# A change to a kernel

A Trainium2 kernel in raw Bass. Each change is traced through the code before it is run; then its result is given, and at the end why.

## The inputs

From the reference program:

~~~python
kernel_name = 'mk_adj_preln_d4_adj_64_060e91'
~~~

The reference program's inputs, by name, type and shape:

~~~text
x: float32 [4096, 64]
adj: float32 [4096, 4096]
L0_gnn_W: float32 [64, 64]
L0_gnn_b: float32 [64]
L0_gnn_scale: float32 []
L0_gnn_Wq: float32 [64, 64]
L0_gnn_bq: float32 [64]
L0_gnn_scale_q: float32 []
L0_gnn_Wk: float32 [64, 64]
L0_gnn_bk: float32 [64]
L0_gnn_scale_k: float32 []
L0_gnn_att_bias: float32 []
L0_gnn_att_scale: float32 []
L1_gnn_weight: float32 [64, 64]
L1_gnn_bias: float32 [64]
L2_gnn_t: float32 [1]
L3_gnn_W: float32 [64, 128]
~~~

## The kernel

This version passes the check below. Parts that the changes do not touch are left out, as marked.

~~~python
from contextlib import ExitStack
import concourse.bass as bass
from concourse import mybir
F32 = mybir.dt.float32
F16 = mybir.dt.float16
BF16 = mybir.dt.bfloat16
F8 = mybir.dt.float8e4
I32 = mybir.dt.int32
I16 = mybir.dt.int16
ALU = mybir.AluOpType
ACT = mybir.ActivationFunctionType
AX = mybir.AxisListType
P = 128
LO = 2.0 ** 11
CUT = 100
BIAS = 127
EPS = 1e-5
TINY = 1e-8
FLT_MAX = 3.4028235e38
RSQRT_SEED = float(0x5F3759DF)
NC_ = P + 2 * 64 + 2
def gnn_program(nc, x_in, adj_in, w0_in, wqk_in, scalars_in, w1_in, w3h_in, w3n_in, consts_in, rank_in, out):
    N, D = x_in.shape
    T = N // P
    CH = 512
    CT = CH // P
    C = N // CH
    HALF = T // 2
    assert D == 64 and T == 32 and C == 8
    ctx = ExitStack()
    with ctx:
        def sb(name, shape, dt):
            return ctx.enter_context(nc.sbuf_tensor(name, shape, dt))
        def sem(name):
            return ctx.enter_context(nc.semaphore(name))
        adj8 = sb("adj8", [P, C, T, CH], F8)
        x = sb("x", [P, T, D], F32)
        feat = sb("feat", [P, T, D], F32)
        keys = sb("keys", [P, 2, N], F16)
        queries = sb("queries", [P, N], F16)
# ... lines 41 to 55 left out
        ident16 = sb("ident16", [P, P], F16)
        rank_w = sb("rank_w", [P, P], BF16)
        carry_w = sb("carry_w", [P, P], BF16)
        st = sb("st", [P, 6, HALF], F32)
        stlq = sb("stlq", [P, 6 * 2 * 16], F32)
        stp = sb("stp", [P, 6, CT], F32)
# ... lines 62 to 65 left out
        GT = HALF
        QT = 8
        turned = scratch[:, 0:4096].rearrange("p (r n) -> p r n", r=2)
        pair_rows = [scratch[:, at:at + 5 * D // 2 * QT].bitcast(F16).rearrange("p (t w) -> p t w", t=QT)
                     for at in (4096, 0)]
        rank_f32 = scratch[:, 4096:4352]
        stl = scratch[:, 5376:5568].rearrange("p (k t) -> p k t", k=6)
        stq = stlq[:, :].rearrange("p (k r t) -> p k r t", k=6, r=2)
        pairs_a = scratch[:, 0:2048].bitcast(F16).rearrange("p (t w) -> p t w", t=T)
        sums = scratch[:, 2048:4096].rearrange("p (r n) -> p r n", r=4)
        ysb = scratch[:, 4096:5120].rearrange("p (r t d) -> p r t d", r=4, t=CT)
        tmp_p = scratch[:, 5120:5632].rearrange("p (r t d) -> p r t d", r=2, t=CT)
        pairs_b = queries[:, :].rearrange("p (t w) -> p t w", t=T)
        rdeg = keys[:, :, :].rearrange("p a n -> p (a n)").bitcast(F32)
        att_bytes = att[:, :, :].rearrange("p r n -> p (r n)")
        NW = 8
        weights = att_bytes[:, 0:NW * CH // 2].bitcast(BF16).rearrange("p (r n) -> p r n", r=NW)
        weight_bits = att_bytes[:, 0:NW * CH // 2].bitcast(I16).rearrange("p (r n) -> p r n", r=NW)
        squares = att_bytes.rearrange("p (r n) -> p r n", r=3)
        qk_rows = squares[:, 2, :].rearrange("p (t w) -> p t w", t=QT)
        tmp_v = att_bytes[:, 2048:2560].rearrange("p (r t d) -> p r t d", r=2, t=CT)
        h_turned = att_bytes[:, 0:2 * CH].rearrange("p (r n) -> p r n", r=2)
        ps = ctx.enter_context(nc.psum_tensor("ps", [P, 8, CH], F32))
        ps_flat = ps[:, :, :].rearrange("p b n -> p (b n)")
        ps16 = ps_flat.bitcast(F16).rearrange("p (b n) -> p b n", b=8)
        x_loaded = [sem(f"x_loaded{g}") for g in range(2)]
        small_loaded = sem("small_loaded")
        scal_loaded = sem("scal_loaded")
        consts_loaded = sem("consts_loaded")
        warmed = sem("warmed")
        adj_loaded = [[sem(f"adj_loaded{c}_{h}") for h in range(2)] for c in range(C)]
        consts_cast = sem("consts_cast")
        ones_set = sem("ones_set")
# ... lines 99 to 108 left out
        qk_factor_pool = sem("qk_factor_pool")
        qk_rows_ready = sem("qk_rows_ready")
        high_ready = sem("high_ready")
        ln_centred = sem("ln_centred")
        h_ready = sem("h_ready")
# ... lines 114 to 123 left out
        pairs_turned = sem("pairs_turned")
        pairs_stored = sem("pairs_stored")
        z_ready = sem("z_ready")
        sig_ready = sem("sig_ready")
        att_ready = sem("att_ready")
        att_used = sem("att_used")
        y_copied = [sem(f"y_copied{l}") for l in range(4)]
# ... lines 131 to 136 left out
        sum_ready = {l: sem(f"sum_ready{l}") for l in (2, 3)}
        sum_copied = [sem(f"sum_copied{l}") for l in range(4)]
        count_ready = sem("count_ready")
        deg_read = sem("deg_read")
        deg_ready = sem("deg_ready")
        y_ready = [sem(f"y_ready{l}") for l in range(4)]
        h3_turned_ps = sem("h3_turned_ps")
        h3_turned_sb = sem("h3_turned_sb")
        out_ready = sem("out_ready")
        out_stored = sem("out_stored")
        def chunk_tiles(c):
            return slice(c * CT, (c + 1) * CT)
        L0_CHUNKS = list(range(C))[::-1]
        STEPS = T // 2
        L0 = [(c, (k + STEPS // 2) % STEPS) for c in L0_CHUNKS for k in range(STEPS)]
        ROUND = C // 2
        L1 = [(r, b, r * ROUND + q) for r in range(2) for b in range(T)[::-1] for q in range(ROUND)]
        OPEN = 6
        QK_POOL = [1, 3]
        BY_DVE = {0: [], 1: [4, 5, 6], 2: [0, 1, 3, 4, 6, 7]}
        BY_POOL = {0: L0_CHUNKS, 1: [0, 1, 2, 3, 7], 2: [2, 5]}
        def wait_updated(eng, layer, chunks):
            for by, done in ((BY_DVE[layer], node_dve[layer]), (BY_POOL[layer], node_pool[layer])):
                last = max([by.index(c) + 1 for c in chunks if c in by], default=0)
                if last:
                    eng.wait_ge(done, last)
        def chain(eng, counter):
            n = [0]
            def do(ins):
                n[0] += 1
                ins.then_inc(counter, 1)
                eng.wait_ge(counter, n[0])
            return do
        def rsqrt(eng, do, y, v, t, vh):
            do(eng.tensor_scalar(y.bitcast(I32), v.bitcast(I32), -0.5, RSQRT_SEED, ALU.mult, ALU.add))
            do(eng.tensor_scalar(vh, v, -0.5, 1.0, ALU.mult, ALU.mult))
            for _ in range(3):
                do(eng.tensor_tensor(t, y, y, ALU.mult))
                do(eng.tensor_tensor(t, t, vh, ALU.mult))
                if eng is gpsimd:
                    do(eng.tensor_scalar(t, t, 1.0, 1.5, ALU.mult, ALU.add))
                    do(eng.tensor_tensor(y, y, t, ALU.mult))
                else:
                    do(eng.scalar_tensor_tensor(y, t, 1.5, y, ALU.add, ALU.mult))
        def lorentz_factor(eng, do, S, scale_times, done):
            scale_times(eng, do, S)
            do(eng.tensor_tensor(S[2], S[0], S[0], ALU.mult))
            do(eng.tensor_scalar(S[2], S[2], 1.0, -1.0, ALU.mult, ALU.add))
            do(eng.tensor_scalar(S[1], S[1], FLT_MAX, TINY, ALU.min, ALU.max))
            do(eng.tensor_tensor(S[1], S[1], S[2], ALU.mult))
            rsqrt(eng, do, S[3], S[1], S[4], S[5])
            eng.tensor_tensor(S[3], S[3], S[2], ALU.mult).then_inc(done, 1)
        def feature_times(eng, do, S):
            do(eng.tensor_scalar(S[0], S[0], exps[:, 0:1], 1.1, ALU.mult, ALU.add))
        def qk_times(eng, do, S):
            times = S[0].rearrange("p (t s) -> p t s", s=2)
            do(eng.tensor_tensor(times, times, exps[:, 1:3].unsqueeze(1).to_broadcast([P, QT, 2]), ALU.mult))
            do(eng.tensor_scalar(S[0], S[0], 1.0, 1.1, ALU.mult, ALU.add))
        def qk_stats(u):
            return [stq[:, k, u % 2, :] for k in range(6)]
        def row_sum(eng, do, total, v, work):
            if eng is not gpsimd:
                do(eng.tensor_reduce(total, v, AX.X, ALU.add))
                return
            width = D // 2
            do(eng.tensor_tensor(work[:, :, 0:width], v[:, :, 0:width], v[:, :, width:D], ALU.add))
            while width > 2:
                width //= 2
                do(eng.tensor_tensor(work[:, :, 0:width], work[:, :, 0:width], work[:, :, width:2 * width], ALU.add))
            do(eng.tensor_tensor(total, work[:, :, 0], work[:, :, 1], ALU.add))
        def spread(v, n):
            return v.unsqueeze(2).to_broadcast([P, v.shape[1], n])
        def node_update(eng, do, layer, c, y, s, tmp, pairs, done):
            on_dve = eng is not gpsimd
            tiles = chunk_tiles(c)
            X, H = x[:, tiles, :], feat[:, tiles, :]
# ... lines 213 to 248 left out
            if on_dve:
                do(eng.scalar_tensor_tensor(h, a, 0.0, spread(s[:, 2], D), ALU.max, ALU.mult))
            else:
                do(eng.tensor_scalar(a, a, FLT_MAX, 0.0, ALU.min, ALU.max))
                do(eng.tensor_tensor(h, a, spread(s[:, 2], D), ALU.mult))
            hi, lo = pairs[:, tiles, 0:D], pairs[:, tiles, D:2 * D]
            do(eng.tensor_scalar(hi, h, 1.0, 1.0, ALU.mult, ALU.mult))
            do(eng.tensor_tensor(a, h, hi, ALU.subtract))
            if layer == 0:
                do(eng.tensor_tensor(X, X, scal[:, 5:5 + D].unsqueeze(1).to_broadcast([P, CT, D]), ALU.add))
            eng.tensor_scalar(lo, a, LO, 1.0, ALU.mult, ALU.mult).then_inc(done, 1)
            eng.wait_ge(done, (BY_DVE if on_dve else BY_POOL)[layer].index(c) + 1)
        gpsimd = nc.gpsimd
        block = ctx.enter_context(nc.Block())
        @block.sync
        def _(sp):
            xr = x_in.rearrange("(t p) d -> p t d", p=P)
            for g in (1, 0):
                sp.dma_start(x[:, g * GT:(g + 1) * GT, :], xr[:, g * GT:(g + 1) * GT, :]).then_inc(x_loaded[g], 16)
            for dst, src in ((w0, w0_in), (wqk, wqk_in), (rank_f32, rank_in), (c1, w1_in),
                             (w3h, w3h_in), (c3, w3n_in)):
                sp.dma_start(dst[:, :], src).then_inc(small_loaded, 16)
            outr = out.rearrange("(t p) d -> p t d", p=P)
            for c in range(C):
                sp.wait_ge(out_ready, c + 1)
                sp.dma_start(outr[:, chunk_tiles(c), :], x[:, chunk_tiles(c), :]).then_inc(out_stored, 16)
            sp.wait_ge(out_stored, 16 * C)
        @block.gpsimd
        def _(pool):
            for c in L0_CHUNKS:
                for h in (1, 0):
                    dst = adj8[:, c, h * HALF:(h + 1) * HALF, :].rearrange("p b n -> p (b n)")
                    src = adj_in[:, c, h * HALF * CH:(h + 1) * HALF * CH]
                    pool.dma_start(dst, src, max_dma_last_dim=2048).then_inc(adj_loaded[c][h], 16)
            assert pool is gpsimd
            do = chain(pool, pool_step)
            pool.wait_ge(exps_ready, 1)
            for u in QK_POOL:
                pool.wait_ge(qk_summed, u + 1)
                lorentz_factor(pool, do, qk_stats(u), qk_times, qk_factor_pool)
            pool.wait_ge(pairs_stored, 3 * T // QT)
            for layer, pairs in ((0, pairs_a), (1, pairs_b), (2, pairs_a)):
                for c in BY_POOL[layer]:
                    n = L0_CHUNKS.index(c) if layer == 0 else c
                    pool.wait_ge(y_copied[layer], n + 1)
                    node_update(pool, do, layer, c, ysb[:, n % 4], stp, tmp_p, pairs, node_pool[layer])
        @block.scalar
        def _(act):
            act.dma_start(scal_row[:, :], scalars_in).then_inc(scal_loaded, 16)
            act.dma_start(consts[:, :], consts_in).then_inc(consts_loaded, 16)
            act.wait_ge(scal_spread, 1)
            act.activation(scal[:, :], ps[:, 7, 0:5 + D], ACT.Copy).then_inc(scal_copied, 1)
            act.wait_ge(scal_copied, 1)
            act.activation(exps[:, :], scal[:, 0:3], ACT.Exp).then_inc(exps_ready, 1)
            act.wait_ge(exps_ready, 1)
            act.activation(warm[:, :], scal[:, 0:1], ACT.Sigmoid).then_inc(warmed, 1)
            for g in range(2):
                act.wait_ge(ln_centred, g + 1)
                for q in range(2):
                    tiles = slice((1 - g) * GT + q * QT, (1 - g) * GT + (q + 1) * QT)
                    act.activation(squares[:, g, q * QT * D:(q + 1) * QT * D].rearrange("p (t d) -> p t d", d=D),
                                   feat[:, tiles, :], ACT.Square).then_inc(ln_squares, 1)
            def turned_to_sb(u, ps_sem, sb_sem):
                act.wait_ge(ps_sem, u + 1)
                act.activation(turned[0:D, u // 2, (u % 2) * QT * P:(u % 2 + 1) * QT * P],
                               ps_flat[0:D, (u % 2) * QT * P:(u % 2 + 1) * QT * P], ACT.Copy).then_inc(sb_sem, 1)
            def lorentz_inputs(view, sq, times, ready, n, acted):
                act.wait_ge(ready, n + 1)
                act.activation(times, view[..., 0], ACT.Sigmoid).then_inc(acted, 1)
                act.activation(sq, view, ACT.Square).then_inc(acted, 1)
            def feat_inputs(g):
                lin = ps_flat[:, (4 + 2 * g) * CH:(6 + 2 * g) * CH].rearrange("p (t d) -> p t d", d=D)
                lorentz_inputs(lin, squares[:, (2 + g) % 3, :].rearrange("p (t d) -> p t d", d=D),
                               stl[:, 0, g * GT:(g + 1) * GT], lin_ready, 2 * g + 1, lin_acted)
            def qk_inputs(u):
                if u >= 2:
                    act.wait_ge(qk_rows_ready, u - 1)
                lin = ps_flat[:, (4 + 2 * (u % 2)) * CH:(6 + 2 * (u % 2)) * CH]
                lorentz_inputs(lin.rearrange("p (t s d) -> p t s d", s=2, d=D),
                               squares[:, (u + 1) % 2, :].rearrange("p (t s d) -> p t s d", s=2, d=D),
                               stq[:, 0, u % 2, :].rearrange("p (t s) -> p t s", s=2),
                               qk_ready, u, qk_acted)
            def high_halves(u):
                act.wait_ge(qk_rows_ready, u + 1)
                if u >= 2:
                    act.wait_ge(pairs_turned, 3 * (u - 1))
                rows = pair_rows[u % 2]
                act.activation(rows[:, :, D:2 * D], qk_rows[:, :, D:2 * D], ACT.Copy).then_inc(high_ready, 1)
                act.activation(rows[:, :, 3 * D:4 * D], qk_rows[:, :, 0:D], ACT.Copy).then_inc(high_ready, 1)
            def store_pairs(u):
                tiles = (1 - u // 2) * GT + u % 2 * QT
                cols = slice(tiles * P, (tiles + QT) * P)
                for m, dst in enumerate((keys[:, 0, cols], keys[:, 1, cols], queries[:, cols])):
                    act.wait_ge(pairs_turned, 3 * u + m + 1)
                    act.activation(dst, ps16[:, m, :], ACT.Copy).then_inc(pairs_stored, 1)
            for u in range(2):
                turned_to_sb(u, h_turned_ps, h_turned_sb)
            feat_inputs(0)
            for u in range(2, 4):
                turned_to_sb(u, h_turned_ps, h_turned_sb)
            feat_inputs(1)
            for u in range(2):
                turned_to_sb(u, f_turned_ps, f_turned_sb)
            qk_inputs(0)
            for u in range(2, 4):
                turned_to_sb(u, f_turned_ps, f_turned_sb)
            qk_inputs(1)
            high_halves(0)
            qk_inputs(2)
            high_halves(1)
            store_pairs(0)
            qk_inputs(3)
            store_pairs(1)
            for u in (2, 3):
                high_halves(u)
                store_pairs(u)
            act.wait_ge(z_params, 1)
            for n in range(len(L0) + 5):
                if n < len(L0):
                    act.wait_ge(z_ready, n + 1)
                    z = ps[:, 2 * (n % 3):2 * (n % 3) + 2, :]
                    act.activation(z, z, ACT.Sigmoid, scale=zscale[:, :], bias=zbias[:, :]).then_inc(sig_ready, 1)
                if n >= STEPS and n % STEPS == 2 or n == len(L0) + 2:
                    i = (n - 3) // STEPS
                    act.wait_ge(att_used, (i + 1) * STEPS)
                    act.activation(sums[:, i % 4, :], ps[:, 6 + i % 2, :], ACT.Copy).then_inc(sum_copied[0], 1)
                if n >= STEPS and n % STEPS == 4 or n == len(L0) + 4:
                    i = (n - 5) // STEPS
                    act.wait_ge(y_ready[0], i + 1)
                    if i >= 4:
                        wait_updated(act, 0, [L0_CHUNKS[i - 4]])
                    act.activation(ysb[:, i % 4], ps[:, 6 + i % 2, 0:CT * D].rearrange("p (t d) -> p t d", d=D),
                                   ACT.Copy).then_inc(y_copied[0], 1)
            for r in range(2):
                for n in range(r * len(L1) // 2, (r + 1) * len(L1) // 2):
                    if n % 2 == 0:
                        act.wait_ge(rank_ready, n + 1)
                        if n >= NW:
                            act.wait_ge(weight_used, n - NW + 1)
                        act.activation(weight_bits[:, n % NW, :], ps[:, L1[n][2] % ROUND, :], ACT.Relu)\
                           .then_inc(weight_act, 1)
                for q in range(ROUND):
                    c = r * ROUND + q
                    act.wait_ge(weight_used, (r + 1) * len(L1) // 2 - ROUND + q + 1)
                    act.activation(sums[:, q, :], ps[:, 4 + q, :], ACT.Copy).then_inc(sum_copied[1], 1)
                for q in range(ROUND):
                    c = r * ROUND + q
                    act.wait_ge(y_ready[1], c + 1)
                    if c < 4:
                        wait_updated(act, 0, L0_CHUNKS[4:])
                    else:
                        wait_updated(act, 1, [c - 4])
                    act.activation(ysb[:, c % 4], ps[:, q, 0:CT * D].rearrange("p (t d) -> p t d", d=D), ACT.Copy).then_inc(y_copied[1], 1)
            for c in range(C):
                act.wait_ge(sum_ready[2], c + 1)
                act.activation(sums[:, c % 4, :], ps[:, c % OPEN, :], ACT.Copy).then_inc(sum_copied[2], 1)
                act.wait_ge(y_ready[2], c + 1)
                if c < 4:
# ... lines 407 to 409 left out
                act.activation(ysb[:, c % 4], ps[:, 6 + c % 2, 0:CT * D].rearrange("p (t d) -> p t d", d=D),
                               ACT.Copy).then_inc(y_copied[2], 1)
            for c in range(C):
                act.wait_ge(h3_turned_ps, c + 1)
                if c >= 2:
                    act.wait_ge(y_ready[3], c - 1)
                act.activation(h_turned[0:D, c % 2, :], ps[0:D, 6, :], ACT.Copy).then_inc(h3_turned_sb, 1)
        @block.tensor
        def _(pe):
            pe.wait_ge(scal_loaded, 16)
            pe.wait_ge(ones_set, 1)
            pe.matmul(ps[:, 7, 0:5 + D], ones_row[:, :], scal_row[:, :], start=True, stop=True).then_inc(scal_spread, 1)
            pe.wait_ge(scal_copied, 1)
            def turn(u, ready, ps_sem, free_sem, n):
                pe.wait_ge(ready, u // 2 + 1)
                if n:
                    pe.wait_ge(free_sem, n)
                for t in range(QT):
                    at = u % 2 * QT + t
                    last = pe.transpose(ps_flat[0:D, at * P:(at + 1) * P], feat[:, (1 - u // 2) * GT + at, :], ident)
                last.then_inc(ps_sem, 1)
            def linear(u):
                pe.wait_ge(h_turned_sb, u + 1)
                for t in range(QT):
                    at = u % 2 * QT + t
                    last = pe.matmul(ps[:, 4 + u, t * D:(t + 1) * D], turned[0:D + 1, u // 2, at * P:(at + 1) * P],
                                     w0[:, :], start=t == 0, stop=True, skip_group_check=True)
                last.then_inc(lin_ready, 1)
            def linear_qk(u):
                pe.wait_ge(f_turned_sb, u + 1)
                if u < 2:
                    pe.wait_ge(feat_ready, u + 1)
                else:
                    pe.wait_ge(qk_rows_ready, u - 1)
                for t in range(QT):
                    b = 4 + 2 * (u % 2) + t // 4
                    last = pe.matmul(ps[:, b, (t % 4) * P:(t % 4 + 1) * P],
                                     turned[0:D + 1, u // 2, (u % 2 * QT + t) * P:(u % 2 * QT + t + 1) * P],
                                     wqk[:, :], start=t % 4 == 0, stop=True, skip_group_check=True)
                last.then_inc(qk_ready, 1)
            def turn_pairs(u):
                pe.wait_ge(qk_pairs, u + 1)
                if u == 0:
                    pe.wait_ge(f_turned_sb, 4)
                for m, at in enumerate((D, 0, 3 * D)):
                    if u:
                        pe.wait_ge(pairs_stored, 3 * (u - 1) + m + 1)
                    for t in range(QT):
                        last = pe.transpose(ps16[:, m, t * P:(t + 1) * P], pair_rows[u % 2][:, t, at:at + P], ident16[:, :])
                    last.then_inc(pairs_turned, 1)
            pe.wait_ge(consts_loaded, 16)
            turn(0, h_ready, h_turned_ps, None, 0)
            turn(1, h_ready, h_turned_ps, None, 0)
            pe.wait_ge(small_loaded, 16 * 6)
            pe.wait_ge(ones_set, 3)
            linear(0)
            linear(1)
            turn(2, h_ready, h_turned_ps, h_turned_sb, 1)
# ... lines 468 to 470 left out
            turn(0, feat_ready, f_turned_ps, h_turned_sb, 3)
            turn(1, feat_ready, f_turned_ps, h_turned_sb, 4)
            linear_qk(0)
            turn(2, feat_ready, f_turned_ps, f_turned_sb, 1)
            turn(3, feat_ready, f_turned_ps, f_turned_sb, 2)
            linear_qk(1)
            linear_qk(2)
            turn_pairs(0)
            linear_qk(3)
            for u in (1, 2, 3):
                turn_pairs(u)
            def combine(layer, c, slot, bank):
                pe.wait_ge(sum_copied[layer], c + 1)
                for t in range(CT):
                    y = ps[:, bank, t * D:(t + 1) * D]
                    w = {0: both, 1: c1[:, :], 2: c2, 3: c3[:, :]}[layer]
                    last = pe.matmul(y, sums[:, slot, t * P:(t + 1) * P], w, start=t == 0, stop=layer != 3,
                                     skip_group_check=True)
                    if layer == 3:
                        last = pe.matmul(y, h_turned[0:D, c % 2, t * P:(t + 1) * P], w3h[:, :], start=False,
                                         stop=True, skip_group_check=True)
                last.then_inc(y_ready[layer], 1)
            LAG = 2
            for n in range(len(L0) + LAG + 4):
                if n < len(L0):
                    c, k = L0[n]
                    if n == 0:
                        pe.wait_ge(pairs_stored, 3 * T // QT)
                    if n >= 3:
                        pe.wait_ge(att_ready, n - 2)
                    for h in range(2):
                        z = ps[:, 2 * (n % 3) + h, :]
                        j = slice((2 * k + h) * P, (2 * k + h + 1) * P)
                        q = queries[:, c * CH:(c + 1) * CH]
                        pe.matmul(z, keys[:, 0, j], q, start=True, stop=False)
                        last = pe.matmul(z, keys[:, 1, j], q, start=False, stop=True)
                    last.then_inc(z_ready, 1)
                if LAG <= n < len(L0) + LAG:
                    m = n - LAG
                    c, k = L0[m]
                    i, first = m // STEPS, m % STEPS == 0
                    if first and i >= 2:
                        pe.wait_ge(y_copied[0], i - 1)
                    pe.wait_ge(att_ready, m + 1)
                    for h in range(2):
                        last = pe.matmul(ps[h * D:(h + 1) * D, 6 + i % 2, :], feat[:, 2 * k + h, :],
                                         att[:, m % 3, h * CH:(h + 1) * CH], start=first,
                                         stop=m % STEPS == STEPS - 1)
                    last.then_inc(att_used, 1)
                if n >= STEPS + LAG + 3 and (n - LAG - 3) % STEPS == 0 or n == len(L0) + LAG + 3:
                    combine(0, (n - LAG - 3) // STEPS - 1, ((n - LAG - 3) // STEPS - 1) % 4,
                            6 + ((n - LAG - 3) // STEPS - 1) % 2)
            pe.wait_ge(consts_cast, 5)
            HALF1 = len(L1) // 2
            for r in range(2):
                for s in range(HALF1 + LAG):
                    if s < HALF1:
# ... lines 528 to 530 left out
                        if r == 0 and s == 0:
                            pe.wait_ge(att_ready, len(L0))
                        if r == 1 and s < ROUND:
                            pe.wait_ge(y_copied[1], s + 1)
                        pe.matmul(ps[:, q, :], rank_w[:, :], adj8[:, c, b, :], start=b == T - 1, stop=True,
                                  skip_group_check=True).then_inc(rank_ready, 1)
                    if s >= LAG:
# ... lines 538 to 540 left out
                        if n % 2 == 0:
                            pe.wait_ge(weight_act, n // 2 + 1)
                        else:
                            pe.wait_ge(weight_dve, n // 2 + 1)
                        last = pe.matmul(ps[:, q, :], carry_w[:, :], adj8[:, c, b, :], start=False, stop=True,
                                         skip_group_check=True)
                        if b == 0:
                            last.then_inc(count_ready, 1)
                        if r == 0 and b % CT == CT - 1:
                            wait_updated(pe, 0, [b // CT])
                        if r == 0 and b == T - 1:
                            pe.wait_ge(y_copied[0], C)
                        if r == 1 and b == T - 1:
                            pe.wait_ge(sum_copied[1], ROUND)
                        last = pe.matmul(ps[:, 4 + q, :], pairs_a[:, b, :], weights[:, n % NW, :], start=b == T - 1,
                                         stop=b == 0)
                        last.then_inc(weight_used, 1)
                for q in range(ROUND):
                    if q == 0:
                        pe.wait_ge(deg_read, r * ROUND + ROUND)
                    combine(1, r * ROUND + q, q, q)
            def aggregate(layer, pairs, c, blocks, first, final):
                for b in blocks:
                    last = pe.matmul(ps[:, c % OPEN, :], pairs[:, b, :], adj8[:, c, b, :],
                                     start=first and b == blocks[0], stop=final and b == blocks[-1])
                if final:
                    last.then_inc(sum_ready[layer], 1)
            def chunk_blocks(a, b):
                return list(range(a * CT, b * CT))
            for layer, pairs in ((2, pairs_b), (3, pairs_a)):
                segments = [(0, 4), (4, 5), (5, 6), (6, 7), (7, 8)] if layer == 2 else \
                    [(0, 2), (2, 3), (3, 4), (4, 5), (5, 6), (6, 7), (7, 8)]
                for a, b in segments[:-1]:
                    wait_updated(pe, layer - 1, range(a, b))
                    for c in range(OPEN):
                        if a == 0 and layer == 2:
                            pe.wait_ge(y_copied[1], C)
                        if a == 0 and layer == 3:
                            pe.wait_ge(sum_copied[2], c + 1 + (OPEN if c < C - OPEN else 0))
                        aggregate(layer, pairs, c, chunk_blocks(a, b), a == 0, False)
                a, b = segments[-1]
                wait_updated(pe, layer - 1, range(a, b))
                for c in range(C + 1):
                    if c < OPEN:
                        aggregate(layer, pairs, c, chunk_blocks(a, b), False, True)
                    elif c < C:
                        pe.wait_ge(sum_copied[layer], c - OPEN + 1)
                        aggregate(layer, pairs, c, chunk_blocks(0, b), True, True)
                    if layer == 3 and c < C:
# ... lines 590 to 593 left out
                        for t in range(CT):
                            last = pe.transpose(ps[0:D, 6, t * P:(t + 1) * P], feat[:, c * CT + t, :], ident)
                        last.then_inc(h3_turned_ps, 1)
                    if c >= 1:
                        m = c - 1
# ... lines 599 to 606 left out
        def _(dve):
# ... lines 608 to 611 left out
            def rows_of(g):
                tiles = slice((1 - g) * GT, (2 - g) * GT)
                return x[:, tiles, :], feat[:, tiles, :]
            def x_sum(g):
                dve.wait_ge(x_loaded[1 - g], 16)
                do(dve.tensor_reduce(stl[:, g, 0:GT], rows_of(g)[0], AX.X, ALU.add))
            def centre(g):
                X, H = rows_of(g)
                dve.scalar_tensor_tensor(H, spread(stl[:, g, 0:GT], D), -1.0 / D, X, ALU.mult, ALU.add)\
                   .then_inc(ln_centred, 1)
            def variance(g):
                dve.wait_ge(ln_squares, 2 * g + 2)
                sq = squares[:, g, :].rearrange("p (t d) -> p t d", d=D)
                do(dve.tensor_reduce(st[:, 2, :], sq, AX.X, ALU.add))
                do(dve.tensor_scalar(st[:, 2, :], st[:, 2, :], 1.0 / D, EPS, ALU.mult, ALU.add))
            def normalise(g):
                rsqrt(dve, do, st[:, 3, :], st[:, 2, :], st[:, 4, :], st[:, 5, :])
                H = rows_of(g)[1]
                dve.wait_ge(ln_centred, g + 1)
                dve.scalar_tensor_tensor(H, H, 0.0, spread(st[:, 3, :], D), ALU.max, ALU.mult)\
                   .then_inc(h_ready, 1)
# ... lines 633 to 646 left out
            dve.wait_ge(consts_loaded, 16)
            dve.tensor_copy(ident16[:, :], ident).then_inc(consts_cast, 1)
            dve.tensor_copy(rank_w[:, :], rank_f32[:, 0:P]).then_inc(consts_cast, 1)
            dve.tensor_copy(carry_w[:, :], rank_f32[:, P:2 * P]).then_inc(consts_cast, 1)
            dve.tensor_scalar(c1[:, :], c1[:, :], hilo1, None, ALU.mult).then_inc(consts_cast, 1)
            dve.tensor_scalar(c3[:, :], c3[:, :], hilo3, None, ALU.mult).then_inc(consts_cast, 1)
            def feature_stats(g):
                return [stl[:, k, g * GT:(g + 1) * GT] for k in range(6)]
            def sum_squares(g):
                sq = squares[:, (2 + g) % 3, :].rearrange("p (t d) -> p t d", d=D)
                dve.wait_ge(lin_acted, 2 * g + 2)
                do(dve.tensor_reduce(feature_stats(g)[1], sq[:, :, 1:D], AX.X, ALU.add))
                lorentz_factor(dve, do, feature_stats(g), feature_times, lin_factor)
                dve.wait_ge(lin_factor, g + 1)
            def features(g):
                lin = ps_flat[:, (4 + 2 * g) * CH:(6 + 2 * g) * CH].rearrange("p (t d) -> p t d", d=D)
                F = feat[:, (1 - g) * GT:(2 - g) * GT, :]
                dve.wait_ge(h_turned_ps, 2 * g + 2)
                do(dve.tensor_tensor(F, lin, spread(stl[:, 3, g * GT:(g + 1) * GT], D), ALU.mult))
                dve.tensor_copy(F[:, :, 0], stl[:, 0, g * GT:(g + 1) * GT]).then_inc(feat_ready, 1)
            def qk_sum_squares(u):
                sq = squares[:, (u + 1) % 2, :].rearrange("p (t s d) -> p t s d", s=2, d=D)
                dve.wait_ge(qk_acted, 2 * u + 2)
                dve.tensor_reduce(stq[:, 1, u % 2, :].rearrange("p (t s) -> p t s", s=2), sq[:, :, :, 1:D],
                                  AX.X, ALU.add).then_inc(qk_summed, 1)
            def queries_keys(u):
                lin = ps_flat[:, (4 + 2 * (u % 2)) * CH:(6 + 2 * (u % 2)) * CH]\
                    .rearrange("p (t s d) -> p t s d", s=2, d=D)
                times, factors = (stq[:, k, u % 2, :].rearrange("p (t s) -> p t s", s=2) for k in (0, 3))
                rows = qk_rows.rearrange("p t (s d) -> p t s d", s=2)
                if u in QK_POOL:
                    dve.wait_ge(qk_factor_pool, QK_POOL.index(u) + 1)
                else:
                    lorentz_factor(dve, do, qk_stats(u), qk_times, qk_factor_dve)
                    dve.wait_ge(qk_factor_dve, u // 2 + 1)
                do(dve.tensor_tensor(rows, lin, factors.unsqueeze(3).to_broadcast([P, QT, 2, D]), ALU.mult))
                do(dve.tensor_scalar(rows[:, :, 0, 0], times[:, :, 0], -1.0, None, ALU.mult))
                dve.tensor_copy(rows[:, :, 1, 0], times[:, :, 1]).then_inc(qk_rows_ready, 1)
            def low_halves(u):
                klo, khi, klo2, qhi, qlo = (pair_rows[u % 2][:, :, m * D:(m + 1) * D] for m in range(5))
                dve.wait_ge(high_ready, 2 * u + 2)
                do(dve.tensor_tensor(klo, qk_rows[:, :, D:2 * D], khi, ALU.subtract))
                do(dve.tensor_tensor(qlo, qk_rows[:, :, 0:D], qhi, ALU.subtract))
                dve.tensor_copy(klo2, klo).then_inc(qk_pairs, 1)
            for g in range(2):
                sum_squares(g)
                features(g)
            qk_sum_squares(0)
            queries_keys(0)
            qk_sum_squares(1)
            low_halves(0)
            qk_sum_squares(2)
            queries_keys(1)
            low_halves(1)
            queries_keys(2)
            qk_sum_squares(3)
            low_halves(2)
            queries_keys(3)
            low_halves(3)
            for n, (c, k) in enumerate(L0):
                dve.wait_ge(sig_ready, n + 1)
                if n < 2 * STEPS or k % (STEPS // 2) == 0:
                    dve.wait_ge(adj_loaded[c][1 if 2 * k >= HALF else 0], 16)
                if n >= 3:
                    dve.wait_ge(att_used, n - 2)
                dve.tensor_tensor(att[:, n % 3, :].rearrange("p (h i) -> p h i", h=2),
                                  ps[:, 2 * (n % 3):2 * (n % 3) + 2, :],
                                  adj8[:, c, 2 * k:2 * k + 2, :], ALU.mult).then_inc(att_ready, 1)
            for r in range(2):
                for n in range(r * len(L1) // 2, (r + 1) * len(L1) // 2):
                    if n % 2 == 1:
                        dve.wait_ge(rank_ready, n + 1)
                        if n >= NW:
                            dve.wait_ge(weight_used, n - NW + 1)
                        dve.tensor_scalar(weight_bits[:, n % NW, :], ps[:, L1[n][2] % ROUND, :], 0.0, None, ALU.max)\
                           .then_inc(weight_dve, 1)
                        if r == 1:
                            w = ROUND * CH // (len(L1) // 4)
                            at = (n - len(L1) // 2) // 2 * w
                            dve.wait_ge(deg_read, ROUND)
                            dve.reciprocal(rdeg[:, at:at + w], rdeg[:, at:at + w]).then_inc(deg_ready, 1)
                for q in range(ROUND):
                    c = r * ROUND + q
                    dve.wait_ge(count_ready, c + 1)
                    dve.tensor_scalar(rdeg[:, c * CH:(c + 1) * CH], ps[:, q, :], -1.0 / P, 1.0, ALU.mult, ALU.max)\
                       .then_inc(deg_read, 1)
            for layer, pairs in ((1, pairs_b), (2, pairs_a)):
# ... lines 734 to 736 left out
            SLICES = len(L1) // 4
            for c in range(C + 1):
                if c < C:
                    dve.wait_ge(deg_ready, SLICES + max(0, c - ROUND + 1))
                    dve.wait_ge(sum_ready[3], c + 1)
                    if c == 0:
# ... lines 743 to 745 left out
                    dve.tensor_tensor(sums[:, c % 4, :], ps[:, c % OPEN, :], rdeg[:, c * CH:(c + 1) * CH], ALU.mult)\
                       .then_inc(sum_copied[3], 1)
                    if c < ROUND:
                        at = (c + ROUND) * CH
                        dve.reciprocal(rdeg[:, at:at + CH], rdeg[:, at:at + CH]).then_inc(deg_ready, 1)
                if c >= 1:
                    m = c - 1
                    dve.wait_ge(y_ready[3], m + 1)
                    X = x[:, chunk_tiles(m), :]
                    dve.scalar_tensor_tensor(X, ps[:, 7, 0:CT * D].rearrange("p (t d) -> p t d", d=D), 0.0, X,
                                             ALU.max, ALU.add).then_inc(out_ready, 1)
def kernel(**inputs):
    import numpy as np
# ... lines 759 to 761 left out
    N, D = a["x"].shape
    T, C = N // 128, 8
# ... lines 764 to 790 left out
    args = [nc.dram_tensor(k, v.shape, mybir.dt.from_np(v.dtype), kind="ExternalInput").ap()
            for k, v in arrays.items()]
    out = nc.dram_tensor("out", (N, D), F32, kind="ExternalOutput").ap()
# ... lines 794 to 797 left out
~~~

## The check

Each version is built for the chip and then run in the instruction-level simulator with its race detector on. The run must end, and the outputs must be finite and agree with the reference within bounds. A version can fail by a data race, a semaphore race, a deadlock, NaN or inf, wrong values, a read of memory that it has not written, or a refusal by the build. The simulator fills memory that was never written with NaN and refuses most reads of bytes that still belong to an earlier tile.

## Change 1, to the kernel above

~~~diff
--- before.py
+++ after.py
@@ -81,8 +81,11 @@
         NW = 8
         weights = att_bytes[:, 0:NW * CH // 2].bitcast(BF16).rearrange("p (r n) -> p r n", r=NW)
         weight_bits = att_bytes[:, 0:NW * CH // 2].bitcast(I16).rearrange("p (r n) -> p r n", r=NW)
-        squares = att_bytes.rearrange("p (r n) -> p r n", r=3)
-        qk_rows = squares[:, 2, :].rearrange("p (t w) -> p t w", t=QT)
+        LATE = 2
+        late = adj8[:, 0:LATE, :, :].rearrange("p c b n -> p (c b n)").bitcast(F32)\
+            .rearrange("p (r n) -> p r n", n=QT * P)
+        squares = late[:, 0:3, :]
+        qk_rows = [late[:, 3 + r, :].rearrange("p (t w) -> p t w", t=QT) for r in range(2)]
         tmp_v = att_bytes[:, 2048:2560].rearrange("p (r t d) -> p r t d", r=2, t=CT)
         h_turned = att_bytes[:, 0:2 * CH].rearrange("p (r n) -> p r n", r=2)
         ps = ctx.enter_context(nc.psum_tensor("ps", [P, 8, CH], F32))
@@ -148,7 +151,13 @@
             return slice(c * CT, (c + 1) * CT)
         L0_CHUNKS = list(range(C))[::-1]
         STEPS = T // 2
+        WIDE = STEPS + 2
+        A_IN3, A_H2, A_S2, A_H3, A_S3 = 0, 0, [1, 2, 3], 4, [5, 6, 7]
+        V_L2, V_SQ3, V_Q3, V_L3 = 0, 1, 3, 4
+        P_T2, P_T3 = [1, 2, 3], [5, 6, 7]
         L0 = [(c, (k + STEPS // 2) % STEPS) for c in L0_CHUNKS for k in range(STEPS)]
+        Z_BANK = [(0, 4)[n % 2] if n < WIDE else (0, 4, 2)[(n - WIDE) % 3] for n in range(len(L0))]
+        SUM_BANK = [2] + [6 + i % 2 for i in range(1, C)]
         ROUND = C // 2
         L1 = [(r, b, r * ROUND + q) for r in range(2) for b in range(T)[::-1] for q in range(ROUND)]
         OPEN = 6
@@ -275,11 +284,13 @@
             sp.wait_ge(out_stored, 16 * C)
         @block.gpsimd
         def _(pool):
-            for c in L0_CHUNKS:
-                for h in (1, 0):
-                    dst = adj8[:, c, h * HALF:(h + 1) * HALF, :].rearrange("p b n -> p (b n)")
-                    src = adj_in[:, c, h * HALF * CH:(h + 1) * HALF * CH]
-                    pool.dma_start(dst, src, max_dma_last_dim=2048).then_inc(adj_loaded[c][h], 16)
+            def load(chunks):
+                for c in chunks:
+                    for h in (1, 0):
+                        dst = adj8[:, c, h * HALF:(h + 1) * HALF, :].rearrange("p b n -> p (b n)")
+                        src = adj_in[:, c, h * HALF * CH:(h + 1) * HALF * CH]
+                        pool.dma_start(dst, src, max_dma_last_dim=2048).then_inc(adj_loaded[c][h], 16)
+            load(L0_CHUNKS[:-LATE])
             assert pool is gpsimd
             do = chain(pool, pool_step)
             pool.wait_ge(exps_ready, 1)
@@ -287,6 +298,7 @@
                 pool.wait_ge(qk_summed, u + 1)
                 lorentz_factor(pool, do, qk_stats(u), qk_times, qk_factor_pool)
             pool.wait_ge(pairs_stored, 3 * T // QT)
+            load(L0_CHUNKS[-LATE:])
             for layer, pairs in ((0, pairs_a), (1, pairs_b), (2, pairs_a)):
                 for c in BY_POOL[layer]:
                     n = L0_CHUNKS.index(c) if layer == 0 else c
@@ -333,14 +345,15 @@
                 if u >= 2:
                     act.wait_ge(pairs_turned, 3 * (u - 1))
                 rows = pair_rows[u % 2]
-                act.activation(rows[:, :, D:2 * D], qk_rows[:, :, D:2 * D], ACT.Copy).then_inc(high_ready, 1)
-                act.activation(rows[:, :, 3 * D:4 * D], qk_rows[:, :, 0:D], ACT.Copy).then_inc(high_ready, 1)
-            def store_pairs(u):
+                act.activation(rows[:, :, D:2 * D], qk_rows[u % 2][:, :, D:2 * D], ACT.Copy).then_inc(high_ready, 1)
+                act.activation(rows[:, :, 3 * D:4 * D], qk_rows[u % 2][:, :, 0:D], ACT.Copy).then_inc(high_ready, 1)
+            def store_pairs(u, pieces=(0, 1, 2)):
                 tiles = (1 - u // 2) * GT + u % 2 * QT
                 cols = slice(tiles * P, (tiles + QT) * P)
-                for m, dst in enumerate((keys[:, 0, cols], keys[:, 1, cols], queries[:, cols])):
+                for m in pieces:
+                    dst = (keys[:, 0, cols], keys[:, 1, cols], queries[:, cols])[m]
                     act.wait_ge(pairs_turned, 3 * u + m + 1)
-                    act.activation(dst, ps16[:, m, :], ACT.Copy).then_inc(pairs_stored, 1)
+                    act.activation(dst, ps16[:, m if u < 2 else 3, :], ACT.Copy).then_inc(pairs_stored, 1)
             for u in range(2):
                 turned_to_sb(u, h_turned_ps, h_turned_sb)
             feat_inputs(0)
@@ -355,23 +368,29 @@
             qk_inputs(1)
             high_halves(0)
             qk_inputs(2)
+            store_pairs(0)
             high_halves(1)
-            store_pairs(0)
-            qk_inputs(3)
             store_pairs(1)
-            for u in (2, 3):
-                high_halves(u)
-                store_pairs(u)
             act.wait_ge(z_params, 1)
             for n in range(len(L0) + 5):
                 if n < len(L0):
                     act.wait_ge(z_ready, n + 1)
-                    z = ps[:, 2 * (n % 3):2 * (n % 3) + 2, :]
+                    z = ps[:, Z_BANK[n]:Z_BANK[n] + 2, :]
                     act.activation(z, z, ACT.Sigmoid, scale=zscale[:, :], bias=zbias[:, :]).then_inc(sig_ready, 1)
+                if n == A_IN3:
+                    qk_inputs(3)
+                if n == A_H2:
+                    high_halves(2)
+                if n in A_S2:
+                    store_pairs(2, [A_S2.index(n)])
+                if n == A_H3:
+                    high_halves(3)
+                if n in A_S3:
+                    store_pairs(3, [A_S3.index(n)])
                 if n >= STEPS and n % STEPS == 2 or n == len(L0) + 2:
                     i = (n - 3) // STEPS
                     act.wait_ge(att_used, (i + 1) * STEPS)
-                    act.activation(sums[:, i % 4, :], ps[:, 6 + i % 2, :], ACT.Copy).then_inc(sum_copied[0], 1)
+                    act.activation(sums[:, i % 4, :], ps[:, SUM_BANK[i], :], ACT.Copy).then_inc(sum_copied[0], 1)
                 if n >= STEPS and n % STEPS == 4 or n == len(L0) + 4:
                     i = (n - 5) // STEPS
                     act.wait_ge(y_ready[0], i + 1)
@@ -447,15 +466,17 @@
                                      turned[0:D + 1, u // 2, (u % 2 * QT + t) * P:(u % 2 * QT + t + 1) * P],
                                      wqk[:, :], start=t % 4 == 0, stop=True, skip_group_check=True)
                 last.then_inc(qk_ready, 1)
-            def turn_pairs(u):
+            def turn_pairs(u, pieces=(0, 1, 2)):
                 pe.wait_ge(qk_pairs, u + 1)
                 if u == 0:
                     pe.wait_ge(f_turned_sb, 4)
-                for m, at in enumerate((D, 0, 3 * D)):
+                for m in pieces:
                     if u:
-                        pe.wait_ge(pairs_stored, 3 * (u - 1) + m + 1)
+                        pe.wait_ge(pairs_stored, 3 * u + m if u >= 2 else m + 1)
+                    at = (D, 0, 3 * D)[m]
                     for t in range(QT):
-                        last = pe.transpose(ps16[:, m, t * P:(t + 1) * P], pair_rows[u % 2][:, t, at:at + P], ident16[:, :])
+                        last = pe.transpose(ps16[:, m if u < 2 else 3, t * P:(t + 1) * P],
+                                            pair_rows[u % 2][:, t, at:at + P], ident16[:, :])
                     last.then_inc(pairs_turned, 1)
             pe.wait_ge(consts_loaded, 16)
             turn(0, h_ready, h_turned_ps, None, 0)
@@ -477,8 +498,7 @@
             linear_qk(2)
             turn_pairs(0)
             linear_qk(3)
-            for u in (1, 2, 3):
-                turn_pairs(u)
+            turn_pairs(1)
             def combine(layer, c, slot, bank):
                 pe.wait_ge(sum_copied[layer], c + 1)
                 for t in range(CT):
@@ -495,16 +515,26 @@
                 if n < len(L0):
                     c, k = L0[n]
                     if n == 0:
-                        pe.wait_ge(pairs_stored, 3 * T // QT)
-                    if n >= 3:
-                        pe.wait_ge(att_ready, n - 2)
+                        pe.wait_ge(pairs_stored, 3 * 2)
+                    elif n == 1:
+                        pe.wait_ge(qk_rows_ready, 3)
+                    elif Z_BANK[n] not in Z_BANK[:n]:
+                        pe.wait_ge(sum_copied[0], 1)
+                    else:
+                        pe.wait_ge(att_ready, max(m for m in range(n) if Z_BANK[m] == Z_BANK[n]) + 1)
+                    if n == STEPS // 2:
+                        pe.wait_ge(pairs_stored, 3 * 4)
                     for h in range(2):
-                        z = ps[:, 2 * (n % 3) + h, :]
+                        z = ps[:, Z_BANK[n] + h, :]
                         j = slice((2 * k + h) * P, (2 * k + h + 1) * P)
                         q = queries[:, c * CH:(c + 1) * CH]
                         pe.matmul(z, keys[:, 0, j], q, start=True, stop=False)
                         last = pe.matmul(z, keys[:, 1, j], q, start=False, stop=True)
                     last.then_inc(z_ready, 1)
+                if n in P_T2:
+                    turn_pairs(2, [P_T2.index(n)])
+                if n in P_T3:
+                    turn_pairs(3, [P_T3.index(n)])
                 if LAG <= n < len(L0) + LAG:
                     m = n - LAG
                     c, k = L0[m]
@@ -513,7 +543,7 @@
                         pe.wait_ge(y_copied[0], i - 1)
                     pe.wait_ge(att_ready, m + 1)
                     for h in range(2):
-                        last = pe.matmul(ps[h * D:(h + 1) * D, 6 + i % 2, :], feat[:, 2 * k + h, :],
+                        last = pe.matmul(ps[h * D:(h + 1) * D, SUM_BANK[i], :], feat[:, 2 * k + h, :],
                                          att[:, m % 3, h * CH:(h + 1) * CH], start=first,
                                          stop=m % STEPS == STEPS - 1)
                     last.then_inc(att_used, 1)
@@ -673,7 +703,7 @@
                 lin = ps_flat[:, (4 + 2 * (u % 2)) * CH:(6 + 2 * (u % 2)) * CH]\
                     .rearrange("p (t s d) -> p t s d", s=2, d=D)
                 times, factors = (stq[:, k, u % 2, :].rearrange("p (t s) -> p t s", s=2) for k in (0, 3))
-                rows = qk_rows.rearrange("p t (s d) -> p t s d", s=2)
+                rows = qk_rows[u % 2].rearrange("p t (s d) -> p t s d", s=2)
                 if u in QK_POOL:
                     dve.wait_ge(qk_factor_pool, QK_POOL.index(u) + 1)
                 else:
@@ -685,8 +715,8 @@
             def low_halves(u):
                 klo, khi, klo2, qhi, qlo = (pair_rows[u % 2][:, :, m * D:(m + 1) * D] for m in range(5))
                 dve.wait_ge(high_ready, 2 * u + 2)
-                do(dve.tensor_tensor(klo, qk_rows[:, :, D:2 * D], khi, ALU.subtract))
-                do(dve.tensor_tensor(qlo, qk_rows[:, :, 0:D], qhi, ALU.subtract))
+                do(dve.tensor_tensor(klo, qk_rows[u % 2][:, :, D:2 * D], khi, ALU.subtract))
+                do(dve.tensor_tensor(qlo, qk_rows[u % 2][:, :, 0:D], qhi, ALU.subtract))
                 dve.tensor_copy(klo2, klo).then_inc(qk_pairs, 1)
             for g in range(2):
                 sum_squares(g)
@@ -699,10 +729,6 @@
             queries_keys(1)
             low_halves(1)
             queries_keys(2)
-            qk_sum_squares(3)
-            low_halves(2)
-            queries_keys(3)
-            low_halves(3)
             for n, (c, k) in enumerate(L0):
                 dve.wait_ge(sig_ready, n + 1)
                 if n < 2 * STEPS or k % (STEPS // 2) == 0:
@@ -710,8 +736,16 @@
                 if n >= 3:
                     dve.wait_ge(att_used, n - 2)
                 dve.tensor_tensor(att[:, n % 3, :].rearrange("p (h i) -> p h i", h=2),
-                                  ps[:, 2 * (n % 3):2 * (n % 3) + 2, :],
+                                  ps[:, Z_BANK[n]:Z_BANK[n] + 2, :],
                                   adj8[:, c, 2 * k:2 * k + 2, :], ALU.mult).then_inc(att_ready, 1)
+                if n == V_L2:
+                    low_halves(2)
+                if n == V_SQ3:
+                    qk_sum_squares(3)
+                if n == V_Q3:
+                    queries_keys(3)
+                if n == V_L3:
+                    low_halves(3)
             for r in range(2):
                 for n in range(r * len(L1) // 2, (r + 1) * len(L1) // 2):
                     if n % 2 == 1:
~~~

### Trace

1. Hunks in order.
 - Views: `squares` and `qk_rows` move from `att` to F32 views of `adj8` chunks 0 and 1; `qk_rows` becomes two buffers.
 - Constants: schedule positions, `Z_BANK`, `SUM_BANK`.
 - Pool: chunks 7..2 load first, chunks 1 and 0 after `pairs_stored` reaches `3 * T // QT`.
 - ACT: `qk_rows[u % 2]`; `store_pairs` by piece, from bank 3 for u >= 2; `qk_inputs(3)`, `high_halves(2/3)` and `store_pairs(2/3)` move into the L0 loop; z and sum banks follow the tables.
 - PE: `turn_pairs` by piece, bank 3 for u >= 2; new z waits; sum bank table.
 - DVE: `qk_rows[u % 2]`; `low_halves(2)`, `qk_sum_squares(3)`, `queries_keys(3)`, `low_halves(3)` move into the loop.

2. Shapes. `adj8` has 8*32*512 = 131072 bytes per partition. Two chunks are 32768 bytes, or 8192 F32, so `late` is 8 rows of `QT * P` = 1024. `squares` takes rows 0..2 (bytes 0..12287) and `qk_rows` rows 3 and 4 (bytes 12288..20479). A squares row needs GT*D = 1024, and a `qk_rows` buffer is [P, 8, 128]. Both fit, and no SBUF is added. Starts are multiples of 4 bytes, as the Trainium skill requires of an operand. Lines left out (partly left out: kernel, node_update) might name these views; the verdict rests on the printed ones.

3. Can the late loads overwrite live rows? `L0_CHUNKS[:-2]` is 7..2, disjoint from `late`. The count `3 * T // QT` is 12, exactly four stores of three pieces, so the loads follow the last `store_pairs(3, [2])`. That store needs `pairs_turned` 12, hence `qk_pairs` 4, hence `low_halves(3)`, whose two subtractions reading row 4 are waited by `do`. It had waited `high_ready` 8, so ACT's reads are finished. Row 0's last reader, `qk_sum_squares(3)`, increments `qk_summed`, which Pool waits at 4. Row 3's last reader, `low_halves(2)`, also precedes. Every access is ordered before the DMA.

4. Are the chunk loads ordered before their readers? DVE waits `adj_loaded[c][h]` at k = 8 and k = 0 of chunks 1 and 0, the first step of each half. Layer 1's PE reads wait `att_ready` 128. The Pool wait depends on nothing that those chunks feed, so no cycle arises there.

5. Reuse inside the qk pipeline. `queries_keys(2)` writes row 3 after `low_halves(0)` waited `high_ready` 2; `queries_keys(3)` writes row 4 after `low_halves(1)` waited `high_ready` 4. `qk_inputs(3)` writes squares row 0 and stq slot 1 after `qk_rows_ready` 2, when u=1 has used both. `high_halves(2)` waits `pairs_turned` 3 and `high_halves(3)` waits 6, matching `pair_rows[u % 2]`. These are safe.

6. Preloop order. ACT: `qk_inputs(2)`, `store_pairs(0)`, `high_halves(1)`, `store_pairs(1)`. PE: `linear_qk(2)`, `turn_pairs(0)`, `linear_qk(3)` on `qk_rows_ready` 2, `turn_pairs(1)`. DVE's `queries_keys(1)` needs `qk_acted` 6 from `qk_inputs(2)` for the preceding sum, plus Pool's factor. `store_pairs(0)` needs `low_halves(0)`, earlier on DVE. No cycle. For u=1 the wait is `m + 1`, freeing banks 0, 1 and 2 in turn.

7. First loop trips, seeking a deadlock.
 - n=0: PE waits `pairs_stored` 6, which `store_pairs(1)` gives. ACT does the sigmoid, then `qk_inputs(3)` (`qk_ready` 4 is already issued) and `high_halves(2)` (`qk_rows_ready` 3). DVE does att 0, then `low_halves(2)` on `high_ready` 6.
 - n=1: PE waits `qk_rows_ready` 3, issues z 1, then turns piece 0 of u=2 with `pairs_stored` >= 6. ACT stores it after z 1. DVE sums squares on `qk_acted` 8, incremented in ACT's n=0.
 - n=2: PE waits `att_ready` 1, then `pairs_stored` 7, given in ACT's n=1.
 - n=3: DVE needs `att_used` 1, issued by PE at n=2; after att 3, `queries_keys(3)` waits Pool's factor, whose sum was ready at n=1.
 - n=4: ACT's `high_halves(3)` needs `qk_rows_ready` 4; DVE's `low_halves(3)` needs `high_ready` 8. PE at n=4 only needs `att_ready` 3.
 - n=5: the u=3 turn waits `qk_pairs` 4 and `pairs_stored` 9; ACT stored 7, 8, 9 at n=1, 2, 3.
 - n=7, 8: the last turn and store are at n=7; PE's n=8 wait for 12 can be met.

8. Does z read keys or queries too soon? n=0..7 use k=8..15, tiles 16..31, from u=0 and 1; chunk 7's queries are tiles 28..31, from u=1. At n=8 tiles 0..15 start, after all 12 stores. Concurrent u=2 and 3 stores go to columns 0..2047, disjoint from those being read.

9. PSUM banks. z alternates 0-1 and 4-5 through n=17, sum 0 uses bank 2, late transposes bank 3, and qk u=3 holds 6-7.
 - Banks 4-5 held qk u=2; `queries_keys(2)` is its last reader and the n=1 wait covers it.
 - Bank 2's pair piece was stored within count 6. Bank 3's old f_turned data was read by `f_turned_sb` 4.
 - Bank 7 is next written at m=16 under `att_ready` 17, after DVE's `queries_keys(3)` at n=3, which itself followed ACT's read.
 - Bank 6 receives y 0 at n=21, likewise later.
 The Trainium skill says `first_mm` clears bits over one bank and its quadrants, so bank 3 transposes do not disturb the open sum in bank 2.

10. Switch at n=18. Banks: 18 to 0, 19 to 4, 20 to 2. n=18 waits `att_ready` 17 for z 16, n=19 waits 18 for z 17, and n=20 waits `sum_copied[0]` 1. Could n=20 hang? ACT copies sum 0 at n=18 after z_ready 19 and `att_used` 16; PE issued both by its n=18. Bank 3 was stored by count 12. Later, n=21 (bank 0) waits 19 and the last trip, n=127 (109 % 3 = 1, bank 4), waits 125 for z 124. The wait closes this.

11. Sums and y. ACT n=18 gives i=0 and reads bank 2; PE's combine at n=21 writes y to bank 6, and ACT's n=20 copy reads bank 6. PE at n=21 needs `att_ready` 20, met by ACT's n=19 sigmoid, so ACT blocking at n=20 is harmless. i=2 takes bank 6 at m=32 under `y_copied[0]` 1. i=7 uses bank 7 at n=130, 133 and 132 respectively. Layer 1 starts after `att_ready` 128 and `y_copied[0]` 8, covering all banks.

12. Removed aliases and semaphores. `att` no longer aliases squares, and slot reuse still waits `att_used`. `sums` is first written at ACT n=18, after `linear_qk(3)` read `turned`; `ysb` follows the last `pair_rows[0]` turn. Each altered counter has one incrementing engine in a fixed order, so no wait can be met by another increment.

13. Weighing. No fault survives. The riskiest new access is the late adjacency load over `qk_rows` and `squares`; `pool.wait_ge(pairs_stored, 3 * T // QT)` ahead of `load(L0_CHUNKS[-LATE:])` closes it. The forecast is a pass, with the residual risk in left-out lines.

Verdict before the run: it passes the check (chance of passing: 88 in 100).

### Result

The version passed the check.

## Why change 1 passed

A near version deadlocked:

~~~text
DeadlockException: Deadlock detected!
simulate(): machine quiescent with 25 timeline(s) still parked — deadlock:
  core 0 I-177: parked on SemWait { wait: SyncWait { sync_type: semaphore, id: 150, ant_name: Some("pairs_stored"), wait_mode: sem_ge_imm, wait_value: Some(12), wait_reg: None }, receive_overhead_ns: 8 }
  core 0 I-1870: parked on SemWait { wait: SyncWait { sync_type: semaphore, id: 149, ant_name: Some("pairs_turned"), wait_mode: sem_ge_imm, wait_value: Some(12), wait_reg: None }, receive_overhead_ns: 8 }
[cut]
~~~

From that version to this one:

~~~diff
--- before.py
+++ after.py
@@ -155,5 +155,5 @@
         A_IN3, A_H2, A_S2, A_H3, A_S3 = 0, 0, [1, 2, 3], 4, [5, 6, 7]
         V_L2, V_SQ3, V_Q3, V_L3 = 0, 1, 3, 4
-        P_T2, P_T3 = [2, 3, 4], [6, 7, 8]
+        P_T2, P_T3 = [1, 2, 3], [5, 6, 7]
         L0 = [(c, (k + STEPS // 2) % STEPS) for c in L0_CHUNKS for k in range(STEPS)]
         Z_BANK = [(0, 4)[n % 2] if n < WIDE else (0, 4, 2)[(n - WIDE) % 3] for n in range(len(L0))]
~~~

The tightest place is the ninth z step. At `n == STEPS // 2`, which is 8, PE runs `pe.wait_ge(pairs_stored, 3 * 4)` before it issues that trip's z matmuls, while `if n in P_T3:` stands after them. The last piece must therefore be turned on an earlier trip. `P_T2, P_T3 = [1, 2, 3], [5, 6, 7]` does that: at n=7 `turn_pairs(3, [2])` needs only `pairs_stored` 11, raises `pairs_turned` to 12, and lets ACT's n=7 store raise `pairs_stored` to 12.

The near version had `[6, 7, 8]`. By n=8 PE had turned 6 + 3 + 2 = 11 pieces and ACT had stored 11. PE waits for 12 ahead of its own twelfth turn, and ACT waits at n=7 for that turn. The message shows both counts: I-1870 parked on `pairs_turned` 12, which only ACT's last store awaits, and I-177 parked on `pairs_stored` 12. That second wait stands on both PE and Pool, and the message does not name the engine; Pool's copy would be a victim, and PE's likely falls in the cut part.

The rule comes from the code: in the near version PE's program puts a wait before the instruction that its satisfaction depends on.

The trace in hindsight. The forecast was right. Step 7 decided it: it put the last turn and store at n=7 and found the n=8 wait for 12 satisfiable, which is exactly the point where the near version stops. One sentence of step 11 is too strong: in the printed lines layer 1's rank matmuls into banks 0 to 3 start after `att_ready` 128, and the wait for `y_copied[0]` 8 stands later, before the first sums into banks 4 to 7; its conclusion on the banks holds. Steps 2 and 13 note the left-out lines; the pass shows no fault arising from them in the simulated run. The late loads that step 13 ranks as riskiest are indeed held by Pool's wait for 12, but the near run shows the PE schedule of step 7 to be tighter. The pass also settles the bank and reuse checks of steps 9 to 12 for the simulator; a chip run is not run.

To carry over. When pieces of a producer are spread over the trips of an in-order loop that also waits for their full count, check that the last piece is issued before that wait in program order, position inside the trip included.
